# A change to a kernel

A Trainium2 kernel in raw Bass. Each change is traced through the code before it is run; then its result is given, and at the end why.

## The inputs

From the reference program:

~~~python
kernel_name = 'mk_seq_postln_d2_jaxref_r8_0a9ecb'
~~~

The reference program's inputs, by name, type and shape:

~~~text
L0_attn_hidden_states: float32 [8, 1024, 128]
L0_attn_ln_weight: float32 [128]
L0_attn_ln_bias: float32 [128]
L0_attn_k_weight: float32 [512, 128]
L0_attn_q_weight: float32 [512, 128]
L0_attn_bias: float32 [128]
L0_ffn_Wr: float32 [128, 8]
L0_ffn_br: float32 [8]
L0_ffn_W1: float32 [8, 128, 256]
L0_ffn_b1: float32 [8, 256]
L0_ffn_W2: float32 [8, 256, 128]
L0_ffn_b2: float32 [8, 128]
L1_attn_W_in: float32 [128, 512]
L1_attn_conv_w: float32 [256, 1, 4]
L1_attn_conv_b: float32 [256]
L1_attn_A_log: float32 [256, 16]
L1_attn_D: float32 [256]
L1_attn_W_x: float32 [256, 16]
L1_attn_W_dt: float32 [256, 256]
L1_attn_b_dt: float32 [256]
L1_attn_W_out: float32 [256, 128]
L1_ffn_Wg: float32 [128, 8]
L1_ffn_W1: float32 [8, 128, 512]
L1_ffn_W2: float32 [8, 512, 128]
~~~

## The kernel

This version passes the check below. Parts that the changes do not touch are left out, as marked.

~~~python
import math
from contextlib import ExitStack
import concourse.bass as bass
from concourse import mybir
CONSTS = 20
def build_layer_stack(
    nc: bass.Bass,
    x_in, ln_w, ln_b, k_w, q_w, l0_bias,
    wr, br, w1b, b1b, w2b, b2b,
    w_in, conv_w, conv_b, a_log, d_skip, w_x, w_dt, b_dt, w_out,
    wg, w1d, w2d,
    out,
):
    fp32, bf16, u32 = mybir.dt.float32, mybir.dt.bfloat16, mybir.dt.uint32
    ACT = mybir.ActivationFunctionType
    ALU = mybir.AluOpType
    AX = mybir.AxisListType.X
    P = 128
    NB, T, H = x_in.shape
    NT = T // P
    CH = 512
    NC_ = T // CH
    TPC = CH // P
    I = k_w.shape[0]
    NI = I // P
    E = wr.shape[1]
    FB = w1b.shape[2]
    NFB = FB // P
    DI = w_in.shape[1] // 2
    ND = DI // P
    NS = a_log.shape[1]
    TAPS = conv_w.shape[2]
    FD = w1d.shape[2]
    NFD = FD // P
    CAP = T // E
    SLOTS = E * CAP
    assert CAP == P and H == P and NC_ == 2
    HALF = 64
    S_MAX = 1.0 - 1e-6
    N2_SCALE = 2.0 ** 16
    RN_BIAS = 0.5 * math.log(N2_SCALE)
    slot_x = nc.dram_tensor("slot_x", (SLOTS, H), fp32, kind="Internal").ap()
    slot_y = nc.dram_tensor("slot_y", (SLOTS, H), fp32, kind="Internal").ap()
    ctx = ExitStack()
    with ctx:
        def sb(name, shape, dt=fp32):
            return ctx.enter_context(nc.sbuf_tensor(name, shape, dt))
        per, sems = {}, {}
        def sem(name, per_row=0):
            sems[name] = ctx.enter_context(nc.semaphore(name))
            per[name] = per_row
            return sems[name]
        def raised(name, b, k):
            return b * per[name] + k
        def need_rows(eng, name, b):
            if b:
                eng.wait_ge(sems[name], b * per[name])
        ident = sb("ident", [P, P])
        identb = sb("identb", [P, P], bf16)
        onesb = sb("onesb", [P, P], bf16)
        before = sb("before", [P, P], bf16)
# ... lines 62 to 72 left out
        w1b_s = sb("w1b_s", [P, E, FB])
        b1_s = sb("b1_s", [P, E, NFB])
        w2b_s = sb("w2b_s", [P, E, NFB, H])
        b2_p = sb("b2_p", [3 * E, 3, H], bf16)
        win_s = sb("win_s", [P, 2 * DI])
# ... lines 78 to 88 left out
        X = sb("X", [P, NT, H])
        XL = sb("XL", [P, NT, H])
        SQ = sb("SQ", [P, NT, H])
# ... lines 92 to 95 left out
        XD = sb("XD", [P, NT, H])
        YD = Y2
        LAST_LATE = NB - 3
        def x3(b):
            return X3[:, b % 2]
        def got(b):
            return X if b == LAST_LATE else XD
        def summed(b):
            return XL if b == LAST_LATE else Y2
        XT1 = sb("XT1", [P, T])
        XT2 = sb("XT2", [P, T])
        XDT = XT1[:, 0:SLOTS]
        SQA = XT2[:, :].rearrange("p (n h) -> p n h", n=NT)
        OT = SQ[:, :, :].rearrange("p (c r) h -> p c (r h)", c=NC_)
        WIDE = NC_ * NI * CH
        wide = sb("wide", [P, 3 * WIDE])
        def of_a(n):
            return wide[:, n * WIDE:(n + 1) * WIDE].rearrange("p (c i t) -> p c i t", c=NC_, i=NI)
        SC, L1, L2 = of_a(0), of_a(1), of_a(2)
        b2_f, b2_r = X3[0:3 * E, 0, 0, :], X3[0:3 * E, 0, 1, :]
        kn = wide[:, 0:NI * H].rearrange("p (n h) -> p n h", n=NI)
        N_H, N_A = 8, 4
        HS = wide[:, 0:N_H * T].rearrange("p (n t) -> p n t", n=N_H)
        dA = wide[:, N_H * T:(N_H + N_A) * T].rearrange("p (n t) -> p n t", n=N_A)
        hidden = sb("hidden", [P, 5, CH])
        HR, HG = hidden[:, 0:2, :], hidden[:, 2:5, :]
        g3 = sb("g3", [P, NT, 3, E], bf16)
        g3T = sb("g3T", [3 * E, T], bf16)
        XT3 = hidden[:, 0:2, :].rearrange("p a t -> p (a t)")
        XS = sb("XS", [P, ND, TAPS - 1 + T])
        YX = XS[:, :, TAPS - 1:]
        ZS = sb("ZS", [P, ND, T])
        XA = sb("XA", [P, ND, T])
        DT = sb("DT", [P, ND, T])
        SP_ = hidden[:, 0:4, :].rearrange("p a t -> p (a t)").rearrange("p (d t) -> p d t", d=ND)
        bsr = sb("bsr", [P, NT, NS])
        bs3 = sb("bs3", [P, NT, 3, NS], bf16)
        bs3T = sb("bs3T", [HALF + 3 * NS, CH], bf16)
        GE = SP_[:, 0, :].rearrange("p (k f s) -> p k f s", k=2, f=NFD)
        maskb = sb("maskb", [P, NT, E], bf16)
        put_i = sb("put_i", [P, NT], u32)
        get_i = sb("get_i", [P, 2, NT], u32)
        gk = sb("gk", [P, 2, NT])
        eps_a = sb("eps_a", [P, 1])
        eps_l = sb("eps_l", [P, 1])
# ... lines 141 to 145 left out
        def small(tag):
            shapes = {"bst": [P, NT, 6], "mv": [P, NT, 2], "nmr": [P, NT]}
            shapes.update({n_: [P, NT] for n_ in ("lnv", "rstd", "n2", "ln2", "rn", "m1", "m2", "ms", "w1", "w2",
                                                  "pos", "slot", "over")})
            shapes.update({n_: [P, NT, E] for n_ in ("lg", "t8a", "t8b", "oh1", "oh2", "ex")})
            return {n_: sb(n_ + tag, shape) for n_, shape in shapes.items()}
        S1, S2 = small("1"), small("2")
        n2, ln2, rn, ms = S1["n2"], S1["ln2"], S1["rn"], S1["ms"]
        PS = ctx.enter_context(nc.psum_tensor("PS", [P, 8, CH], fp32))
        Z0, GATE, ACC = 0, 2, 3
        def in_bank(k):
            return 4 + (k + 2) % 4
        SPR = 4
        g3T_ps = PS[:, 3, :].bitcast(bf16)
        bs3T_ps = PS[:, 5, :].bitcast(bf16)
        NJ = NC_ * E * NFB
        NK = ND * NS
        NY = NS - 1
        LEAD, EXTRA = 2, 0
        RESIDUAL_AT = 26
        D_AT, A_AT = 0, 7
        POOL_W, POOL_B, POOL_X = 18, 20, 26
        T2_SCALE = 2.0 / math.pi * (2.0 / math.pi) ** 0.125
        T2_BIAS = 0.5 * (2.0 / math.pi) ** 0.125
        for name, n in (
            ("x_loaded", 16), ("out_stored", 16),
            ("vA", 7), ("vB", 22), ("vC", 12), ("vD", 17), ("vN", 1),
            ("aA", 8), ("aB", 1), ("aC", 3), ("aD", 1),
            ("mvA_done", 2), ("mvB_done", 1), ("mvC_done", 1), ("mvD_done", 1),
            ("rstdA_done", 2), ("rstdB_done", 1), ("rstdC_done", 1), ("rstdD_done", 1),
            ("x1_done", 1), ("x2_done", 1), ("x3_done", 1), ("x4_done", 1),
            ("xh_done", 1), ("xbias_done", 1), ("nmrA_done", 1), ("nmrC_done", 1), ("nmrD_done", 1), ("xw_done", 1), ("xln_done", 1), ("sqA_done", 1),
            ("n2_done", 2), ("rn_done", 2), ("qn_done", 1), ("qT_ps_done", 2), ("qT_done", 2),
            ("s_ps_done", 4), ("clip_done", 4), ("logs_done", 2), ("dlog_done", 2), ("atan_done", 2),
            ("t4_done", 1), ("bpow_done", 2), ("xo_ps_done", 2), ("sqX_done", 2), ("yA_done", 1),
            ("x1T_ps_done", 2), ("x1T_done", 2), ("lgB_ps_done", 1), ("mB_done", 1), ("exB_done", 1),
            ("g3_done", 1), ("g3T_ps_done", 1), ("g3T_done", 1),
            ("z_ps_done", NJ), ("relu_done", NJ), ("gate_ps_done", 2 * E),
            ("hg_done", NJ), ("oB_acc_done", NJ), ("oT_done", 2), ("oB_ps_done", 2), ("yB_done", 1),
            ("x2T_ps_done", 2), ("x2T_done", 2), ("xs_ps_done", 4), ("z_in_ps_done", 4), ("xs_done", 4), ("zs_done", 4),
            ("silz_done", 1), ("conv_done", ND), ("xa_done", ND),
            ("dt_ps_done", 4), ("abs_done", 4), ("vrel_done", 4), ("sp_done", ND), ("dt_done", ND),
            ("bs_ps_done", 1), ("bs3_done", 1), ("bs3T_ps_done", 1), ("bs3T_done", 1),
            ("spread_done", NK), ("dA_done", NK), ("scan_done", NK), ("clear_done", NK), ("y_sum_done", ND * NY),
            ("yz_done", ND), ("oC_ps_done", 2), ("x2_kept", 1), ("yC_done", 1),
            ("x3T_ps_done", 2), ("x3T_done", 2), ("lgD_ps_done", 1), ("mD_done", 1), ("exD_done", 1),
            ("mask_done", 1), ("pos_ps_done", 1), ("put_done", 1), ("get_done", 1),
            ("scattered", 16 * NT), ("slots_loaded", 16), ("xdT_ps_done", 2), ("xdT_done", 2),
            ("g_ps_done", E), ("gelu_done", E), ("yD_ps_done", E), ("yD_done", 2), ("slots_stored", 16),
            ("gathered", 16 * NT), ("yF_done", 1),
        ):
            sem(name, n)
        consts_done = sem("consts_done")
        pe_sum_done = sem("pe_sum_done")
        weights_in = sem("weights_in")
        first_in = sem("first_in")
        setup_v = sem("setup_v")
        setup_a = sem("setup_a")
        setup_pe = sem("setup_pe")
        slots_zeroed = sem("slots_zeroed")
        N_FIRST, N_WEIGHTS = 7, 16 + 2 * E
        W_ALL = 16 * N_WEIGHTS
        block = ctx.enter_context(nc.Block())
        def need_apart(eng, name, b, k):
            eng.wait_ge(consts_done, CONSTS)
            eng.wait_ge(sems[name], raised(name, b, k))
        def scans_beside(j):
            before_j, after_j = (LEAD + n + min(n // 2, EXTRA) for n in (j, j + 1))
            return range(before_j, after_j)
        def on_pe(k, shared):
            return shared and k >= LEAD and k % 2 == 0 and k % NS != 0
        def pool_adds(k, shared):
            return sum(n % NS != 0 and not on_pe(n, shared) for n in range(max(k, k // NS * NS + 1) + 1))
        def pe_adds(k):
            return sum(on_pe(n, True) for n in range(k + 1))
        def per_tile(ap):
            return ap[:, :].unsqueeze(2).to_broadcast([P, NT, E])
        def per_row(ap):
            return ap[:, :].unsqueeze(1).to_broadcast([P, NT, H])
        def per_token(ap, n):
            return ap[:, :].unsqueeze(1).to_broadcast([P, NT, n])
        def flat(ap):
            return ap.rearrange("p a b -> p (a b)")
        def outs(i):
            if i < NB - 1:
                return (i - 2,) if i >= 2 else ()
            return (NB - 3, NB - 2) if i == NB - 1 else (NB - 1,)
        def schedule(part):
            def turn(i, has_a, has_b, has_c, has_c1, has_d):
                a, b, c1 = i + 2, i + 1, i + 1
                late = i - 1 if 1 <= i <= LAST_LATE + 1 else None
                inline = i if i > LAST_LATE else None
                if has_a:
                    part("load_x", a)
                if i == -2:
                    part("setup_rest", None)
                part("mix_and_scan", b if has_b else None, i if has_c else None, a if has_a else None, outs(i))
                if late is not None:
                    part("d_load", late)
                if has_a:
# ... lines 246 to 358 left out
            def load_rest():
                for dst, src in loads:
                    sp.dma_start(dst, src, allow_slow_non_contiguous=True).then_inc(weights_in, 16)
                sp.wait_ge(consts_done, 1)
                sp.dma_start(slot_x.rearrange("(e p) d -> p e d", p=P), XD[:, :, :]).then_inc(slots_zeroed, 16)
                sp.wait_ge(slots_zeroed, 16)
            def part(what, b, c=None, a=None, d=()):
                if what == "setup_rest":
                    load_rest()
                elif what == "load_x":
                    need_rows(sp, "yA_done", b)
                    sp.dma_start(X[:, :, :],
                                 x_in[b:b + 1, :, :].rearrange("o (k p) d -> p (o k) d", p=P))\
                        .then_inc(sems["x_loaded"], 16)
                elif what == "d_load":
                    sp.wait_ge(sems["scattered"], raised("scattered", b, 16 * NT))
                    if b == LAST_LATE + 1:
                        sp.wait_ge(sems["xdT_ps_done"], raised("xdT_ps_done", b - 1, 2))
                    elif b:
                        sp.wait_ge(sems["yF_done"], raised("yF_done", b - 1, 1))
                    sp.dma_start(XD[:, :, :], slot_x.rearrange("(e p) d -> p e d", p=P))\
                        .then_inc(sems["slots_loaded"], 16)
                elif what == "d_ffn":
                    if b:
                        sp.wait_ge(sems["gathered"], raised("gathered", b - 1, 16 * NT))
                    sp.wait_ge(sems["yD_done"], raised("yD_done", b, 2))
                    sp.dma_start(slot_y.rearrange("(e p) d -> p e d", p=P), YD[:, :, :])\
                        .then_inc(sems["slots_stored"], 16)
                elif what == "mix_and_scan":
                    for d1 in d:
                        sp.wait_ge(sems["x4_done"], raised("x4_done", d1, 1))
                        sp.dma_start(out[d1:d1 + 1, :, :].rearrange("o (k p) d -> p (o k) d", p=P),
                                     summed(d1)[:, :, :]).then_inc(sems["out_stored"], 16)
# ... lines 392 to 394 left out
        def _(pool):
            g = nc.gpsimd
            n = 0
            def const(ins):
                nonlocal n
                n += 1
                ins.then_inc(consts_done, 1)
                pool.wait_ge(consts_done, n)
            const(g.memset(XD[:, :, :], 0.0))
            const(g.memset(ident[:, :], 0.0))
# ... lines 405 to 416 left out
                const(g.affine_select(out=sel_bs[:, :], in_=sel_bs[:, :], compare_op=ALU.not_equal, fill=1.0,
                                      base=-at, pattern=[[-1, NS]], channel_multiplier=1))
            const(g.iota(first[:, :], pattern=[[-1, E]], base=E, channel_multiplier=0,
                         allow_small_or_imprecise_dtypes=True))
            const(g.iota(base128[:, :], pattern=[[CAP, E]], base=0, channel_multiplier=0,
                         allow_small_or_imprecise_dtypes=True))
            const(g.memset(XS[:, :, 0:TAPS - 1], 0.0))
            assert n == CONSTS
            pool.wait_ge(first_in, 16 * N_FIRST)
            def add_state(c, k, shared=False):
                d, n_ = k // NS, k % NS
                if n_ == 0 or on_pe(k, shared):
                    return
                pool.wait_ge(sems["clear_done"], raised("clear_done", c, k + 1))
                if n_ > 1:
                    pool.wait_ge(sems["y_sum_done"], raised("y_sum_done", c, pool_adds(k, shared) - 1))
                g.tensor_tensor(out=YX[:, d, :], in0=YX[:, d, :], in1=HS[:, k % N_H, :], op=ALU.add)\
                    .then_inc(sems["y_sum_done"], 1)
            def affine(a, n):
                pool.wait_ge(sems["xh_done"], raised("xh_done", a, 1))
                if n == 0:
                    g.tensor_tensor(out=XL[:, :, :], in0=XL[:, :, :], in1=per_row(lnw_bc), op=ALU.mult)\
                        .then_inc(sems["xw_done"], 1)
                elif n == 1:
                    pool.wait_ge(sems["xw_done"], raised("xw_done", a, 1))
                    g.tensor_tensor(out=XL[:, :, :], in0=XL[:, :, :], in1=per_row(lnb_bc), op=ALU.add)\
                        .then_inc(sems["xln_done"], 1)
                else:
                    g.tensor_tensor(out=X[:, :, :], in0=X[:, :, :], in1=per_row(bias_bc), op=ALU.add)\
                        .then_inc(sems["xbias_done"], 1)
            def part(what, b, c=None, a=None, d=()):
                if what == "mix_and_scan":
                    for k in range(LEAD, NK):
                        if c is not None:
                            add_state(c, k, b is None)
                        if a is not None and k in (POOL_W, POOL_B, POOL_X):
                            affine(a, (POOL_W, POOL_B, POOL_X).index(k))
                elif what == "scan_ahead":
                    for k in c:
                        add_state(b, k)
                elif what == "c_delta":
                    d = c
                    pool.wait_ge(sems["sp_done"], raised("sp_done", b, d + 1))
                    pool.wait_ge(sems["vrel_done"], raised("vrel_done", b, NC_ * (d + 1)))
                    g.tensor_tensor(out=DT[:, d, :], in0=DT[:, d, :], in1=SP_[:, d, :], op=ALU.add)\
                        .then_inc(sems["dt_done"], 1)
                elif what == "d_slots":
                    pool.wait_ge(sems["put_done"], raised("put_done", b, 1))
                    if b:
                        pool.wait_ge(sems["slots_loaded"], raised("slots_loaded", b - 1, 16))
                    g.tensor_tensor(out=held_p[:, b:b + 1], in0=bias_bc[:, 0:1], in1=bias_bc[:, 0:1], op=ALU.add)
                    for t in range(NT):
                        g.indirect_dma_start(
                            out=slot_x, out_offset=bass.IndirectOffsetOnAxis(ap=put_i[:, t:t + 1], axis=0),
                            in_=x3(b)[:, t, :], in_offset=None, bounds_check=SLOTS - 1, oob_is_err=False)\
                            .then_inc(sems["scattered"], 16)
                elif what == "d_get":
                    pool.wait_ge(sems["slots_stored"], raised("slots_stored", b, 16))
                    pool.wait_ge(sems["get_done"], raised("get_done", b, 1))
                    g.tensor_tensor(out=held_p[:, NB + b:NB + b + 1], in0=bias_bc[:, 0:1], in1=bias_bc[:, 0:1], op=ALU.add)
                    for t in range(NT):
                        g.indirect_dma_start(
                            out=got(b)[:, t, :], out_offset=None, in_=slot_y,
                            in_offset=bass.IndirectOffsetOnAxis(ap=get_i[:, b % 2, t:t + 1], axis=0))\
                            .then_inc(sems["gathered"], 16)
            schedule(part)
        @block.scalar
        def _(act):
            s = nc.scalar
            LOG_EXP = "natural_log_exp_and_others"
            def inv_root(dst, tmp, src, scale, bias, out_bias, step, b, k):
                s.activation(tmp, src, ACT.Ln, bias=bias, scale=scale).then_inc(sems[step], 1)
                act.wait_ge(sems[step], raised(step, b, k))
                return s.activation(dst, tmp, ACT.Exp, bias=out_bias, scale=-0.5)
            s.preload_act_table_set(LOG_EXP)
            act.wait_ge(first_in, 16 * N_FIRST)
# ... lines 493 to 498 left out
            act.wait_ge(setup_pe, 1)
            s.activation(knT[:, :], PS[:, 6, :], ACT.Copy).then_inc(setup_a, 1)
            def rstd(small, block_name, b, k, eps, step_k):
                act.wait_ge(sems[f"mv{block_name}_done"], raised(f"mv{block_name}_done", b, k))
                inv_root(small["rstd"][:, :], small["lnv"][:, :], small["mv"][:, :, 1], 1.0, eps[:, 0:1], 0.0,
                         f"a{block_name}", b, step_k).then_inc(sems[f"rstd{block_name}_done"], 1)
            def norm_out(small, dst, src, block_name, b, n, done):
                act.wait_ge(sems[f"nmr{block_name}_done"], raised(f"nmr{block_name}_done", b, 1))
                for t in range(2 * n, 2 * n + 2) if n is not None else range(NT):
                    ins = s.activation(dst[:, t, :], src[:, t, :], ACT.Identity,
                                       bias=small["nmr"][:, t:t + 1], scale=small["rstd"][:, t:t + 1])
                if n is None or n == 3:
                    ins.then_inc(sems[done], 1)
            def unit_rows(a, n):
                act.wait_ge(sems["rn_done"], raised("rn_done", a, 1))
                for t in range(2 * n, 2 * n + 2):
                    ins = s.activation(XL[:, t, :], XL[:, t, :], ACT.Copy, scale=rn[:, t:t + 1])
                if n == 3:
                    ins.then_inc(sems["qn_done"], 1)
            def copy_turned(dst, bank, b, ps_name, done):
                for c in range(NC_):
                    act.wait_ge(sems[ps_name], raised(ps_name, b, c + 1))
                    s.activation(dst[:, c * CH:(c + 1) * CH], PS[:, bank + c, :], ACT.Copy)\
                        .then_inc(sems[done], 1)
            def decay(c, k):
                d, n_ = k // NS, k % NS
                if n_ == 0:
                    act.wait_ge(sems["dt_done"], raised("dt_done", c, d + 1))
                if k >= N_A:
                    act.wait_ge(sems["scan_done"], raised("scan_done", c, k - N_A + 1))
                s.activation(dA[:, k % N_A, :], DT[:, d, :], ACT.Exp, scale=nega[:, d, n_:n_ + 1])\
                    .then_inc(sems["dA_done"], 1)
            def square(b, n):
                if n == 0:
                    act.wait_ge(sems["atan_done"], raised("atan_done", b, 2))
                    s.activation(L1[:, 0], SC[:, 0], ACT.Square, bias=t2_bias[:, 0:1], scale=T2_SCALE)\
                        .then_inc(sems["aA"], 1)
                elif n == 1:
                    act.wait_ge(sems["aA"], raised("aA", b, 5))
                    s.activation(L2[:, 0], L1[:, 0], ACT.Square).then_inc(sems["t4_done"], 1)
                elif n == 2:
                    s.activation(L1[:, 1], SC[:, 1], ACT.Square, bias=t2_bias[:, 0:1], scale=T2_SCALE)\
                        .then_inc(sems["aA"], 1)
            def part(what, b, c=None, a=None, d=()):
                if what == "setup_rest_done":
                    act.wait_ge(weights_in, W_ALL)
                    s.activation(nega[:, :, :], nega[:, :, :], ACT.Exp).then_inc(setup_a, 1)
                elif what == "mix_and_scan":
                    if c is not None:
                        act.wait_ge(sems["dt_done"], raised("dt_done", c, ND))
                    for j in range(NJ):
                        if b is not None:
                            e, f = j // NFB % E, j % NFB
                            act.wait_ge(sems["z_ps_done"], raised("z_ps_done", b, j + 1))
                            if j >= 2:
                                act.wait_ge(sems["hg_done"], raised("hg_done", b, j - 1))
                            s.activation(HR[:, j % 2, :], PS[:, Z0 + j % 2, :], ACT.Relu,
                                         bias=b1_s[:, e, f:f + 1]).then_inc(sems["relu_done"], 1)
                            if j == E * NFB + 1:
                                copy_acc(b, 0)
                        if c is not None:
                            for k in scans_beside(j):
                                if k + 2 < NK:
                                    decay(c, k + 2)
                        if c is not None and j == RESIDUAL_AT:
                            if d:
                                act.wait_ge(sems["out_stored"], raised("out_stored", d[-1], 16))
                            s.activation(Y2[:, :, :], X2[:, :, :], ACT.Copy).then_inc(sems["x2_kept"], 1)
                        for n, d1 in enumerate(d):
                            if j == D_AT + 10 * n + 8:
                                rstd(S2, "D", d1, 1, eps_l, 1)
                        if a is not None and j == A_AT + 4:
                            rstd(S1, "A", a, 1, eps_a, 1)
                        for n, d1 in enumerate(d):
                            if 0 <= j - D_AT - 10 * n - 10 < 4:
                                norm_out(S2, summed(d1), summed(d1), "D", d1, j - D_AT - 10 * n - 10, "x4_done")
                        if a is not None and 0 <= j - A_AT - 6 < 4:
                            norm_out(S1, XL, X, "A", a, j - A_AT - 6, "xh_done")
                        if a is not None and j == A_AT + 17:
                            act.wait_ge(sems["xln_done"], raised("xln_done", a, 1))
                            s.activation(SQA, XL[:, :, :], ACT.Square).then_inc(sems["sqA_done"], 1)
                        if a is not None and j == A_AT + 19:
                            act.wait_ge(sems["n2_done"], raised("n2_done", a, 1))
                            inv_root(rn[:, :], ln2[:, :], n2[:, :], N2_SCALE, 0.0, rnb[:, 0:1], "aA", a, 2)\
                                .then_inc(sems["rn_done"], 1)
                        if a is not None and 0 <= j - A_AT - 20 < 4:
                            unit_rows(a, j - A_AT - 20)
                    if b is not None:
                        copy_acc(b, 1)
                elif what == "scan_ahead":
# ... lines 589 to 633 left out
                elif what == "b_route":
                    act.wait_ge(sems["g3T_ps_done"], raised("g3T_ps_done", b, 1))
                    s.activation(g3T[:, :], g3T_ps[0:3 * E, :], ACT.Copy).then_inc(sems["g3T_done"], 1)
                elif what == "c_turn":
                    copy_turned(XT2, 6, b, "x2T_ps_done", "x2T_done")
# ... lines 639 to 692 left out
            def copy_acc(b, h):
                act.wait_ge(sems["oB_acc_done"], raised("oB_acc_done", b, E * NFB * (h + 1)))
                s.activation(OT[:, h, :], PS[:, ACC, :], ACT.Copy).then_inc(sems["oT_done"], 1)
            schedule(part)
        @block.vector
        def _(dve):
            v = nc.vector
            count = {}
            def step(ins, name, b):
                count[name] = count.get(name, 0) + 1
                ins.then_inc(sems[name], 1)
                dve.wait_ge(sems[name], raised(name, b, count[name]))
            def norm_in(small, src, block_name, b, tiles=range(NT)):
                for t in tiles:
                    ins = v.bn_stats(small["bst"][:, t, :], src[:, t, :])
                if tiles.stop < NT:
                    return
                step(ins, "vN" if block_name == "D" else "v" + block_name, b)
                v.memset(held[:, :], 0.0)
                for t in range(NT):
                    ins = v.bn_aggr(small["mv"][:, t, :], small["bst"][:, t, :])
                ins.then_inc(sems[f"mv{block_name}_done"], 1)
            def norm_out(small, dst, src, block_name, b, k, done, tiles=range(NT)):
                dve.wait_ge(sems[f"rstd{block_name}_done"], raised(f"rstd{block_name}_done", b, k))
                for t in tiles:
                    ins = v.tensor_scalar(dst[:, t, :], src[:, t, :], small["mv"][:, t, 0:1],
                                          small["rstd"][:, t:t + 1], ALU.subtract, ALU.mult)
                if tiles.stop == NT:
                    ins.then_inc(sems[done], 1)
            def largest(S, mx, name, b):
                step(v.tensor_reduce(mx[:, :], S["lg"][:, :, :], AX, ALU.max), name, b)
            def first_place(S, mx, oh, name, b):
                step(v.tensor_tensor(out=S["t8a"][:, :, :], in0=S["lg"][:, :, :], in1=per_tile(mx), op=ALU.is_equal),
                     name, b)
                step(v.tensor_tensor(out=S["t8b"][:, :, :], in0=S["t8a"][:, :, :], in1=per_token(first, E),
                                     op=ALU.mult), name, b)
                step(v.tensor_reduce(S["ms"][:, :], S["t8b"][:, :, :], AX, ALU.max), name, b)
                step(v.tensor_tensor(out=oh[:, :, :], in0=S["t8b"][:, :, :], in1=per_tile(S["ms"]), op=ALU.is_equal),
                     name, b)
            def split3(dst, rest, src, name, b):
                step(v.tensor_copy(dst[0], src), name, b)
                step(v.tensor_tensor(out=rest, in0=src, in1=dst[0], op=ALU.subtract), name, b)
                step(v.tensor_copy(dst[1], rest), name, b)
                step(v.tensor_tensor(out=rest, in0=rest, in1=dst[1], op=ALU.subtract), name, b)
                return v.tensor_copy(dst[2], rest)
# ... lines 738 to 763 left out
            def gate_z(c, d, shared):
                dve.wait_ge(sems["y_sum_done"], raised("y_sum_done", c, pool_adds(NS * d + NS - 1, shared)))
                if shared:
                    dve.wait_ge(pe_sum_done, pe_adds(NS * d + NS - 1))
                    v.tensor_tensor(out=YX[:, d, :], in0=YX[:, d, :], in1=flat(PS[:, 2 * d:2 * d + 2, :]),
                                    op=ALU.add).then_inc(setup_v, 1)
                    dve.wait_ge(setup_v, 10 + d)
                v.tensor_tensor(out=YX[:, d, :], in0=YX[:, d, :], in1=ZS[:, d, :], op=ALU.mult)\
                    .then_inc(sems["yz_done"], 1)
            def scan(c, k, shared=False):
                if k < NK:
                    dve.wait_ge(sems["dA_done"], raised("dA_done", c, k + 1))
                    dve.wait_ge(sems["spread_done"], raised("spread_done", c, k + 1))
                    if k >= N_H:
                        if on_pe(k - N_H, shared):
                            dve.wait_ge(pe_sum_done, pe_adds(k - N_H))
                        else:
                            dve.wait_ge(sems["y_sum_done"], raised("y_sum_done", c, pool_adds(k - N_H, shared)))
                    bank = SPR + 2 * (k % 2)
                    v.tensor_tensor_scan(HS[:, k % N_H, :], dA[:, k % N_A, :],
                                         flat(PS[:, bank:bank + 2, :]), 0.0, ALU.mult, ALU.add)\
                        .then_inc(sems["scan_done"], 1)
                if k == NS + NS // 2:
                    gate_z(c, 0, shared)
            def clear(c, k):
                dve.wait_ge(sems["scan_done"], raised("scan_done", c, k + 1))
                if k or c:
                    dve.wait_ge(sems["clear_done"], raised("clear_done", c, k))
                d = k // NS
                if k % NS == 0:
                    v.scalar_tensor_tensor(out=YX[:, d, :], in0=XA[:, d, :], scalar=dsk[:, d:d + 1],
                                           in1=HS[:, k % N_H, :], op0=ALU.mult, op1=ALU.add)\
                        .then_inc(sems["clear_done"], 1)
                else:
                    v.memset(clear_of[:, :], 0.0).then_inc(sems["clear_done"], 1)
            def minus_mean(small, block_name, b):
                dve.wait_ge(sems[f"rstd{block_name}_done"], raised(f"rstd{block_name}_done", b, 1))
                v.scalar_tensor_tensor(out=small["nmr"][:, :], in0=small["mv"][:, :, 0], scalar=-1.0,
                                       in1=small["rstd"][:, :], op0=ALU.mult, op1=ALU.mult)\
                    .then_inc(sems[f"nmr{block_name}_done"], 1)
            def d_out(d, n):
                if n < 4:
                    dve.wait_ge(sems["gathered"], raised("gathered", d, 16 * NT))
                    for t in range(2 * n, 2 * n + 2):
                        ins = v.scalar_tensor_tensor(out=summed(d)[:, t, :], in0=got(d)[:, t, :],
                                                     scalar=gk[:, d % 2, t:t + 1],
                                                     in1=x3(d)[:, t, :], op0=ALU.mult, op1=ALU.add)
                    if n == 3:
                        ins.then_inc(sems["yF_done"], 1)
# ... lines 813 to 816 left out
                    minus_mean(S2, "D", d)
            def a_norm(a, n):
                if n < 4:
                    dve.wait_ge(sems["x_loaded"], raised("x_loaded", a, 16))
                    norm_in(S1, X, "A", a, range(2 * n, 2 * n + 2))
                elif n == 5:
                    minus_mean(S1, "A", a)
                elif n == 18:
                    dve.wait_ge(sems["sqA_done"], raised("sqA_done", a, 1))
                    step(v.tensor_reduce(ms[:, :], SQA, AX, ALU.add), "vA", a)
                    v.tensor_scalar(n2[:, :], ms[:, :], 1e-24, None, ALU.max).then_inc(sems["n2_done"], 1)
            def part(what, b, c=None, a=None, d=()):
                if what == "setup_rest_done":
                    setup_rest()
                elif what == "mix_and_scan":
                    for j in range(NJ):
                        if c is not None:
                            scan(c, scans_beside(j)[0], b is None)
                        if b is not None:
                            dve.wait_ge(sems["gate_ps_done"], raised("gate_ps_done", b, j // NFB + 1))
                            dve.wait_ge(sems["relu_done"], raised("relu_done", b, j + 1))
                            if j >= 3:
                                dve.wait_ge(sems["oB_acc_done"], raised("oB_acc_done", b, j - 2))
                            v.tensor_tensor(out=HG[:, j % 3, :], in0=HR[:, j % 2, :], in1=PS[:, GATE, :],
                                            op=ALU.mult).then_inc(sems["hg_done"], 1)
                        if c is not None:
                            for k in scans_beside(j)[1:]:
                                scan(c, k, b is None)
                            if j == NJ - 1:
                                gate_z(c, ND - 1, b is None)
                        for n, d1 in enumerate(d):
                            if D_AT + 10 * n <= j < D_AT + 10 * n + 10:
                                d_out(d1, j - D_AT - 10 * n)
                        if a is not None and j >= A_AT:
                            a_norm(a, j - A_AT)
                        if c is not None and scans_beside(j)[-1] < NK:
                            clear(c, scans_beside(j)[-1])
                        for n, d1 in enumerate(d):
                            if j == D_AT + 10 * n + 9:
                                assert count.pop("vN") == per["vN"]
                elif what == "scan_ahead":
                    for k in c:
                        scan(b, k)
# ... lines 860 to 873 left out
                elif what == "b_out" and c == 0:
                    for h in range(NC_):
                        dve.wait_ge(sems["oB_ps_done"], raised("oB_ps_done", b, h + 1))
                        x = flat(X1[:, TPC * h:TPC * (h + 1), :])
                        ins = v.tensor_tensor(out=x, in0=PS[:, h, :], in1=x, op=ALU.add)
                    ins.then_inc(sems["yB_done"], 1)
                elif what == "b_out" and c == 1:
                    dve.wait_ge(sems["yB_done"], raised("yB_done", b, 1))
                    norm_in(S1, X1, "B", b)
                elif what == "b_out":
# ... lines 884 to 897 left out
                elif what == "a_mix":
                    for h in (c,):
                        if h == 0:
                            dve.wait_ge(sems["t4_done"], raised("t4_done", b, 1))
                        else:
                            dve.wait_ge(sems["aA"], raised("aA", b, 6))
                            step(v.tensor_tensor(out=L2[:, h], in0=L1[:, h], in1=L1[:, h], op=ALU.mult), "vA", b)
                        step(v.tensor_tensor(out=L2[:, h], in0=L2[:, h], in1=L2[:, h], op=ALU.mult), "vA", b)
                        v.scalar_tensor_tensor(out=L1[:, h], in0=SC[:, h], scalar=math.pi / 4, in1=L2[:, h],
                                               op0=ALU.add, op1=ALU.mult).then_inc(sems["bpow_done"], 1)
                elif what == "a_out" and c == 0:
                    for h in range(NC_):
# ... lines 910 to 986 left out
                elif what == "d_route":
# ... lines 988 to 995 left out
                    step(v.tensor_tensor(out=S["t8a"][:, :, :], in0=S["oh1"][:, :, :], in1=per_token(base128, E),
                                         op=ALU.mult), m, b)
                    step(v.tensor_reduce(S["slot"][:, :], S["t8a"][:, :, :], AX, ALU.add), m, b)
                elif what == "d_slots":
                    S, m = S2, "vD"
                    dve.wait_ge(sems["pos_ps_done"], raised("pos_ps_done", b, 1))
                    step(v.tensor_tensor(out=S["t8b"][:, :, :], in0=S["oh1"][:, :, :],
                                         in1=PS[:, 5, 0:NT * E].rearrange("p (t e) -> p t e", e=E),
                                         op=ALU.mult), m, b)
                    step(v.tensor_reduce(S["pos"][:, :], S["t8b"][:, :, :], AX, ALU.add), m, b)
                    v.tensor_tensor(out=S["slot"][:, :], in0=S["slot"][:, :], in1=S["pos"][:, :], op=ALU.add)
                    step(v.tensor_scalar(S["over"][:, :], S["pos"][:, :], float(CAP), None, ALU.is_ge), m, b)
                    step(v.scalar_tensor_tensor(out=S["ms"][:, :], in0=S["over"][:, :], scalar=float(SLOTS),
                                                in1=S["slot"][:, :], op0=ALU.mult, op1=ALU.add), m, b)
                    if b:
                        dve.wait_ge(sems["scattered"], raised("scattered", b - 1, 16 * NT))
# ... lines 1012 to 1014 left out
                elif what == "d_gate":
# ... lines 1016 to 1018 left out
                    step(v.reciprocal(S["w1"][:, :], S["w1"][:, :]), m, b)
                    step(v.tensor_scalar(S["w2"][:, :], S["over"][:, :], -1.0, 1.0, ALU.mult, ALU.add), m, b)
                    step(v.tensor_tensor(out=gk[:, b % 2, :], in0=S["w1"][:, :], in1=S["w2"][:, :], op=ALU.mult), m, b)
                    assert count.pop("vD") == per["vD"]
            schedule(part)
        @block.tensor
        def _(pe):
# ... lines 1026 to 1033 left out
            def turn(b, src, bank, done, wait_name, wait_k):
                pe.wait_ge(sems[wait_name], raised(wait_name, b, wait_k))
                for t in range(NT):
                    h, r = t // TPC, t % TPC
                    ins = m.transpose(PS[:, bank + h, r * P:(r + 1) * P], src[:, t, :], ident[:, :])
                    if r == TPC - 1:
                        ins.then_inc(sems[done], 1)
            def logits(b, xT, w, bank, xT_done, done):
                pe.wait_ge(sems[xT_done], raised(xT_done, b, 2))
                for t in range(NT):
                    ins = m.matmul(PS[:, bank, t * E:(t + 1) * E], xT[:, t * P:(t + 1) * P], w[:, :],
                                   start=True, stop=True)
                ins.then_inc(sems[done], 1)
            def up(b, j):
                h, e, f = j // (E * NFB), j // NFB % E, j % NFB
                if j >= 2:
                    pe.wait_ge(sems["relu_done"], raised("relu_done", b, j - 1))
                m.matmul(PS[:, Z0 + j % 2, :], w1b_s[:, e, f * P:(f + 1) * P], XT1[:, h * CH:(h + 1) * CH],
                         start=True, stop=True).then_inc(sems["z_ps_done"], 1)
            def gate(b, j):
                h, e = j // (E * NFB), j // NFB % E
                if j:
                    pe.wait_ge(sems["hg_done"], raised("hg_done", b, j))
                m.matmul(PS[:, GATE, :], sel_gate[:, e:e + 1].to_broadcast([3 * E, P]), g3T[:, h * CH:(h + 1) * CH],
                         start=True, stop=True).then_inc(sems["gate_ps_done"], 1)
            def down(b, j):
                h, e, f = j // (E * NFB), j // NFB % E, j % NFB
                if j % (E * NFB) == 0:
                    if h:
                        pe.wait_ge(sems["oT_done"], raised("oT_done", b, h))
                    for i in range(3):
                        m.matmul(PS[:, ACC, :], b2_p[:, i, :], g3T[:, h * CH:(h + 1) * CH],
                                 start=(i == 0), stop=False)
                pe.wait_ge(sems["hg_done"], raised("hg_done", b, j + 1))
                m.matmul(PS[:, ACC, :], w2b_s[:, e, f, :], HG[:, j % 3, :],
                         start=False, stop=(j % (E * NFB) == E * NFB - 1)).then_inc(sems["oB_acc_done"], 1)
            def spread(c, k):
                if k >= 2:
                    pe.wait_ge(sems["scan_done"], raised("scan_done", c, k - 1))
                for h in range(NC_):
                    rows = slice(HALF * h, HALF * h + 3 * NS)
                    ins = m.matmul(PS[:, SPR + 2 * (k % 2) + h, :],
                                   sel_bs[rows, k % NS:k % NS + 1].to_broadcast([3 * NS, P]), bs3T[rows, :],
                                   start=True, stop=True)
                ins.then_inc(sems["spread_done"], 1)
            def spread_ahead(c, k, shared=False):
                if k + 1 < NK:
                    spread(c, k + 1)
                done = k - 1
                if done < NK and on_pe(done, shared):
                    pe.wait_ge(sems["scan_done"], raised("scan_done", c, done + 1))
                    d = done // NS
                    peers = [n for n in range(NS * d, NS * (d + 1)) if on_pe(n, True)]
                    for h in range(NC_):
                        ins = m.matmul(PS[:, 2 * d + h, :], ident[:, :], HS[:, done % N_H, h * CH:(h + 1) * CH],
                                       start=(done == peers[0]), stop=(done == peers[-1]))
                    ins.then_inc(pe_sum_done, 1)
            def part(what, b, c=None, a=None, d=()):
# ... lines 1092 to 1094 left out
                elif what == "mix_and_scan":
                    if b is not None:
                        pe.wait_ge(sems["g3T_done"], raised("g3T_done", b, 1))
                        gate(b, 0)
                    for j in range(NJ):
                        if b is not None:
                            if j + 1 < NJ:
                                up(b, j + 1)
                        if c is not None and len(scans_beside(j)) > 1:
                            spread_ahead(c, scans_beside(j)[0], b is None)
                        if b is not None and j >= 2:
                            down(b, j - 2)
                            if j % NFB == 0:
                                gate(b, j)
                        if c is not None:
                            spread_ahead(c, scans_beside(j)[-1], b is None)
                    if b is not None:
                        down(b, NJ - 2)
                        down(b, NJ - 1)
                elif what == "scan_ahead":
                    if c.start == 0:
# ... lines 1116 to 1129 left out
                elif what == "b_turn_back":
                    for h in range(NC_):
                        pe.wait_ge(sems["oT_done"], raised("oT_done", b, h + 1))
                        for r in range(TPC):
                            ins = m.transpose(PS[:, h, r * P:(r + 1) * P], OT[:, h, r * P:(r + 1) * P],
                                              ident[:, :])
                        ins.then_inc(sems["oB_ps_done"], 1)
                elif what == "a_turn":
                    need_rows(pe, "oT_done", b)
# ... lines 1139 to 1243 left out
_INS = [
# ... lines 1245 to 1249 left out
_OUTS = [((8, 1024, 128), "float32")]
def kernel(**inputs):
# ... lines 1252 to 1257 left out
    for name in _INS:
        a = _np.ascontiguousarray(inputs[name])
        arrays[f"in_{name}_dram"] = a
        args.append(nc.dram_tensor(f"in_{name}_dram", a.shape, _mybir.dt.from_np(a.dtype), kind="ExternalInput").ap())
    for i, (shape, dtype) in enumerate(_OUTS):
        dt = _mybir.dt.from_np(_np.dtype(dtype))
        args.append(nc.dram_tensor(f"out_{i}_dram", shape, dt, kind="ExternalOutput").ap())
# ... lines 1265 to 1269 left out
~~~

## The check

Each version is built for the chip and then run in the instruction-level simulator with its race detector on. The run must end, and the outputs must be finite and agree with the reference within bounds. A version can fail by a data race, a semaphore race, a deadlock, NaN or inf, wrong values, a read of memory that it has not written, or a refusal by the build. The simulator fills memory that was never written with NaN and refuses most reads of bytes that still belong to an earlier tile. The race detector takes semaphore waits and drains, with what follows from them, as order. Queue order serves between TensorE's matmuls and transposes, except in the row-tile case below; on another engine it does not order a compute instruction's write after an earlier compute instruction's read, whatever the distance. It also counts as data races, when nothing orders them, two engines on one PSUM bank and 32-partition quadrant, reads included; two matmuls from different row tiles of one tiling mode into one bank and quadrant; and two Pool instructions in which different Q7 cores both read or both write the same 16 partitions, the cores being counted from each operand's start partition. A wait on an engine's compute instruction covers its earlier compute instructions. Most reads of SBUF or PSUM bytes last written under another tensor's name are refused, padding included.

## Change 1, to the kernel above

~~~diff
--- before.py
+++ after.py
@@ -119,6 +119,7 @@
         dA = wide[:, N_H * T:(N_H + N_A) * T].rearrange("p (n t) -> p n t", n=N_A)
         hidden = sb("hidden", [P, 5, CH])
         HR, HG = hidden[:, 0:2, :], hidden[:, 2:5, :]
+        gate_sb = sb("gate_sb", [P, CH])
         g3 = sb("g3", [P, NT, 3, E], bf16)
         g3T = sb("g3T", [3 * E, T], bf16)
         XT3 = hidden[:, 0:2, :].rearrange("p a t -> p (a t)")
@@ -181,7 +182,7 @@
             ("x1T_ps_done", 2), ("x1T_done", 2), ("lgB_ps_done", 1), ("mB_done", 1), ("exB_done", 1),
             ("g3_done", 1), ("g3T_ps_done", 1), ("g3T_done", 1),
             ("z_ps_done", NJ), ("relu_done", NJ), ("gate_ps_done", 2 * E),
-            ("hg_done", NJ), ("oB_acc_done", NJ), ("oT_done", 2), ("oB_ps_done", 2), ("yB_done", 1),
+            ("hg_done", NJ - NJ // 4), ("hg_pool_done", NJ // 4), ("gate_sb_done", NJ // 4), ("oB_acc_done", NJ), ("oT_done", 2), ("oB_ps_done", 2), ("yB_done", 1),
             ("x2T_ps_done", 2), ("x2T_done", 2), ("xs_ps_done", 4), ("z_in_ps_done", 4), ("xs_done", 4), ("zs_done", 4),
             ("silz_done", 1), ("conv_done", ND), ("xa_done", ND),
             ("dt_ps_done", 4), ("abs_done", 4), ("vrel_done", 4), ("sp_done", ND), ("dt_done", ND),
@@ -209,6 +210,12 @@
         def need_apart(eng, name, b, k):
             eng.wait_ge(consts_done, CONSTS)
             eng.wait_ge(sems[name], raised(name, b, k))
+        def by_pool(j):
+            return j % 4 == 3
+        def need_gated(eng, b, n):
+            eng.wait_ge(sems["hg_done"], raised("hg_done", b, n - n // 4))
+            if b or n >= 4:
+                eng.wait_ge(sems["hg_pool_done"], raised("hg_pool_done", b, n // 4))
         def scans_beside(j):
             before_j, after_j = (LEAD + n + min(n // 2, EXTRA) for n in (j, j + 1))
             return range(before_j, after_j)
@@ -432,6 +439,13 @@
                     pool.wait_ge(sems["y_sum_done"], raised("y_sum_done", c, pool_adds(k, shared) - 1))
                 g.tensor_tensor(out=YX[:, d, :], in0=YX[:, d, :], in1=HS[:, k % N_H, :], op=ALU.add)\
                     .then_inc(sems["y_sum_done"], 1)
+            def gated(b, j):
+                pool.wait_ge(sems["gate_sb_done"], raised("gate_sb_done", b, j // 4 + 1))
+                pool.wait_ge(sems["relu_done"], raised("relu_done", b, j + 1))
+                if j >= 3:
+                    pool.wait_ge(sems["oB_acc_done"], raised("oB_acc_done", b, j - 2))
+                g.tensor_tensor(out=HG[:, j % 3, :], in0=HR[:, j % 2, :], in1=gate_sb[:, :], op=ALU.mult)\
+                    .then_inc(sems["hg_pool_done"], 1)
             def affine(a, n):
                 pool.wait_ge(sems["xh_done"], raised("xh_done", a, 1))
                 if n == 0:
@@ -446,9 +460,11 @@
                         .then_inc(sems["xbias_done"], 1)
             def part(what, b, c=None, a=None, d=()):
                 if what == "mix_and_scan":
-                    for k in range(LEAD, NK):
-                        if c is not None:
+                    for k in range(LEAD, NK + 2):
+                        if c is not None and k < NK:
                             add_state(c, k, b is None)
+                        if b is not None and by_pool(k - 1):
+                            gated(b, k - 1)
                         if a is not None and k in (POOL_W, POOL_B, POOL_X):
                             affine(a, (POOL_W, POOL_B, POOL_X).index(k))
                 elif what == "scan_ahead":
@@ -549,9 +565,14 @@
                     for j in range(NJ):
                         if b is not None:
                             e, f = j // NFB % E, j % NFB
+                            if by_pool(j):
+                                if b or j >= 4:
+                                    act.wait_ge(sems["hg_pool_done"], raised("hg_pool_done", b, j // 4))
+                                act.wait_ge(sems["gate_ps_done"], raised("gate_ps_done", b, j // NFB + 1))
+                                s.activation(gate_sb[:, :], PS[:, GATE, :], ACT.Copy).then_inc(sems["gate_sb_done"], 1)
                             act.wait_ge(sems["z_ps_done"], raised("z_ps_done", b, j + 1))
                             if j >= 2:
-                                act.wait_ge(sems["hg_done"], raised("hg_done", b, j - 1))
+                                need_gated(act, b, j - 1)
                             s.activation(HR[:, j % 2, :], PS[:, Z0 + j % 2, :], ACT.Relu,
                                          bias=b1_s[:, e, f:f + 1]).then_inc(sems["relu_done"], 1)
                             if j == E * NFB + 1:
@@ -832,7 +853,7 @@
                     for j in range(NJ):
                         if c is not None:
                             scan(c, scans_beside(j)[0], b is None)
-                        if b is not None:
+                        if b is not None and not by_pool(j):
                             dve.wait_ge(sems["gate_ps_done"], raised("gate_ps_done", b, j // NFB + 1))
                             dve.wait_ge(sems["relu_done"], raised("relu_done", b, j + 1))
                             if j >= 3:
@@ -1053,7 +1074,7 @@
             def gate(b, j):
                 h, e = j // (E * NFB), j // NFB % E
                 if j:
-                    pe.wait_ge(sems["hg_done"], raised("hg_done", b, j))
+                    need_gated(pe, b, j)
                 m.matmul(PS[:, GATE, :], sel_gate[:, e:e + 1].to_broadcast([3 * E, P]), g3T[:, h * CH:(h + 1) * CH],
                          start=True, stop=True).then_inc(sems["gate_ps_done"], 1)
             def down(b, j):
@@ -1064,7 +1085,7 @@
                     for i in range(3):
                         m.matmul(PS[:, ACC, :], b2_p[:, i, :], g3T[:, h * CH:(h + 1) * CH],
                                  start=(i == 0), stop=False)
-                pe.wait_ge(sems["hg_done"], raised("hg_done", b, j + 1))
+                need_gated(pe, b, j + 1)
                 m.matmul(PS[:, ACC, :], w2b_s[:, e, f, :], HG[:, j % 3, :],
                          start=False, stop=(j % (E * NFB) == E * NFB - 1)).then_inc(sems["oB_acc_done"], 1)
             def spread(c, k):
~~~

### Trace

1. The diff, hunk by hunk.
- New SBUF tensor `gate_sb`, [P, CH] fp32, 2 KiB per partition.
- `hg_done` per row becomes `NJ - NJ // 4`; new semaphores `hg_pool_done` and `gate_sb_done`, `NJ // 4` each.
- New helpers `by_pool(j)` (j % 4 == 3) and `need_gated(eng, b, n)`.
- Pool gains `gated(b, j)`: reads HR and `gate_sb`, writes HG.
- Pool's loop becomes `range(LEAD, NK + 2)` and calls `gated(b, k - 1)`.
- ACT at j % 4 == 3 copies `PS[:, GATE, :]` (bank 2) to `gate_sb`; its relu wait becomes `need_gated(act, b, j - 1)`.
- DVE skips j % 4 == 3.
- PE's `gate` and `down` use `need_gated`.

2. Sizes. The output is 8 x 1024 x 128, so T=1024, NC_=2, CAP=128, E=8. SP_ views 4*512 columns as ND rows of T, so ND=2. `gate_ps_done` has 2*E=16 per row and is raised at each j % NFB == 0. The visible constants (RESIDUAL_AT 26, scan index j+2, guards against NK) fit NFB=2, NJ=32 and NS=16, NK=32. EXTRA=0 makes `scans_beside(j)` the single index j+2.

3. Are the counts right? The items among 0..n-1 with j % 4 == 3 number n//4. n=3 gives hg 3, pool 0; n=4 gives 3 and 1; n=32 gives 24 and 8. Those equal the per-row values 24 and 8. Pool's k runs 2..33, so k-1 runs 1..32 and hits 3, 7, ..., 31: eight calls. `gate_sb_done` waits j//4+1, 1 to 8. Each semaphore is raised by one engine only, so no wait can be met by a different increment among the printed lines.

4. HG and HR. At j=3 Pool writes HG slot 0 after `oB_acc_done` 1, that is after down(0) read it. At j=7 it writes slot 1 after count 5, past down(4), which used slot 1. At j=31, slot 1 again, count 29, past down(28). ACT's relu at j=5 rewrites HR slot 1 only after `need_gated(act, b, 4)`, which includes pool item 3. PE's `down(b, 3)` waits `need_gated(pe, b, 4)`: pool count 1. These accesses are closed.

5. `gate_sb`: who writes it before the first read? ACT's copy at j=3, whole [P, 512], and Pool waits `gate_sb_done` 1. The rewrite at j=7 waits `hg_pool_done` 1, and in row 1 at j=3 it waits raised(1, 0)=8. Both directions are ordered. Operands: Pool touches only HR, HG and `gate_sb`, all SBUF, which respects the rule in the Trainium skill's PSUM page that GpSimd cannot touch PSUM. The SBUF total cannot be formed from the printed lines; growth is 2 KiB.

6. Can the queues lock up? Pool at k=4 does `add_state(c, 4)`, waiting `clear_done` 5, which DVE raises at the end of its j=2, before anything needs pool item 3. PE's gate(4) needs item 3, which needs relu 4, `gate_sb_done` 1 and `oB_acc_done` 1; all come from ACT j=3 and PE j=2. Middle: `affine(a, 0)` at k=18 waits `xh_done`, raised by ACT at j=16; ACT's relu at 16 needs item 14 and earlier, and Pool did item 15 at k=16. ACT at j=24 waits `xln_done`, given by Pool at k=20 after gated(19). Last: gated(31) at k=32 waits `oB_acc_done` 29, from PE's down(28) at j=30. No cycle appears.

7. Bank 2 has a new reader. Which waits stand between ACT's copy and DVE's reads of the same bank? NFB=2 makes items 2 and 3 share one gate matmul, gate(b, 2). First row, b=0, in queue order:
- PE: gate(0, 2) after hg_done 2; it raises `gate_ps_done` to 2.
- ACT j=2: relu into HR slot 0, `relu_done` 3.
- DVE j=2: waits `gate_ps_done` 2 and `relu_done` 3, then `v.tensor_tensor(... in1=PS[:, GATE, :])`, raises `hg_done` to 3.
- ACT j=3: the pool wait is skipped (`if b or j >= 4`); it waits `gate_ps_done` raised(0, 2)=2, then `s.activation(gate_sb[:, :], PS[:, GATE, :], ACT.Copy)`.

8. Does anything order DVE's item 2 read before that copy? `gate_ps_done` 2 follows hg items 0 and 1, not item 2. ACT's `need_gated(act, b, 2)` at j=3 is placed after the copy, and even it asks for `hg_done` 2 only. The z_ps wait also comes after the copy. Is the reverse order present? DVE item 2 waits on relu 3, issued before the copy, so the copy does not precede it either. Nothing closes the pair.

9. Could other work between ACT's j=2 and j=3 supply it? The turn with b=0 at i=-1 has no c, since `has_c` belongs to i (schedule is partly left out); even with c, decay(c, 6) waits only for `scan_done` 3, the scan with k=2, which DVE issued at j=0. `rstd` for A is at j=11, and D's at j=8. None falls here. DVE item 2 and ACT copy 3 both become ready soon after relu 3, on all 128 partitions of bank 2.

10. Is it the same at later places? At j=7, `hg_pool_done` 1 covers item 3 and `gate_ps_done` 4 covers items up to 5; DVE's item 6 read of bank 2 is again unordered. At j=31 item 30 is the open one. If NFB were 4, items 0..3 would share a gate matmul and still item 2 would be open. So the finding does not hang on NFB=2.

11. Do two reads matter? The PSUM page of the Trainium skill says two engines on one bank and quadrant collide, a ScalarE read with a VectorE read included, and the check counts reads too. Against PE the new read is closed: gate(b, 4) waits `hg_pool_done` 1, which follows `gate_sb_done`.

12. Weighing. Counts, HG/HR reuse, `gate_sb` and the queues hold. The bank 2 pair, ACT copy at j=3 against DVE multiply at j=2, is unordered in the first row and in every group of four. The forecast is that the race detector reports a PSUM bank conflict before any value is compared.

Verdict before the run: it fails with a data race (chance of passing: 4 in 100).

### Result

The version failed with a data race.

~~~text
PsumBankConflict: PSUM bank conflict (core 0): DVE READ(PS) and the earlier Activation READ(PS) both use PSUM bank 2, partitions 0-31, and nothing orders them: the earlier instruction is Activation instruction #53 and engine DVE is only synchronized with Activation instructions through #52.
Prior Instruction I-1789 : ACT Activation wait:S[gate_ps_done]>=2 out=[dt.float32@gate_sb_set:[[512, 128], [1, 512]]] in=[dt.float32@PS_set+1024:[[4096, 128], [1, 512]], 0, 1, 0] func=ActivationFunctionType.Copy  update:S[gate_sb_done]++1
Current Instruction I-5091 : DVE TensorTensor wait:S[relu_done]>=3 out=[dt.float32@hidden_set+2048:[[2560, 128], [1, 512]]] in=[dt.float32@hidden_set:[[2560, 128], [1, 512]], dt.float32@PS_set+1024:[[4096, 128], [1, 512]]] op=AluOpType.mult  update:S[hg_done]++1
~~~

## Trying a fix

Steps 7 and 8 found this fault: in PSUM bank 2, Activation's copy after `gate_ps_done` >= 2 (j=3) and DVE's multiply after `relu_done` >= 3 (item 2) are unordered. The copy must first wait for items 0 to j-1; one `need_gated(act, b, j)` mends every group.

~~~diff
--- before.py
+++ after.py
@@ -567,6 +567,5 @@
                             e, f = j // NFB % E, j % NFB
                             if by_pool(j):
-                                if b or j >= 4:
-                                    act.wait_ge(sems["hg_pool_done"], raised("hg_pool_done", b, j // 4))
+                                need_gated(act, b, j)
                                 act.wait_ge(sems["gate_ps_done"], raised("gate_ps_done", b, j // NFB + 1))
                                 s.activation(gate_sb[:, :], PS[:, GATE, :], ACT.Copy).then_inc(sems["gate_sb_done"], 1)
~~~

At j=3 the copy now waits `hg_done` 3, which includes item 2; at j=31 it waits 24 and pool count 7. The old pool wait is kept inside the helper. DVE's next read of bank 2 follows a gate matmul that waits for the Pool item. DVE item j-1 needs only relu j, issued earlier by ACT, and `oB_acc_done` j-3, so no cycle appears. Left-out uses of `hg_done` or `hidden` remain the main risk. Chance of passing: 88 in 100.

The patched version passed the check.

The run confirms the order between copy and multiply, not behaviour on a chip, where the patched version was not run. This cures the fault. ACT's copy and relu j no longer overlap DVE's item j-1; copying after the relu, behind this wait, would also order them and spare the relu. "needs only relu j" is false: item j-1 also waits `gate_ps_done` and DVE's earlier queue. At j=31 `down(b, 31)`, not the next row's gate, waits for the Pool item.

## Why change 1 failed

The rule that decides is in the check: two engines on one PSUM bank and quadrant need an order, reads included. Before the change DVE alone read the gate's product in this loop, and PE's `gate`, except at j=0, waited for every earlier item of the row.

The Trainium skill's PSUM page measured ScalarE and VectorE reads colliding there, with error 1004 and mostly wrong data, so results on a chip would be harmed when the two overlap.

The trace in hindsight. The forecast was right, and step 8 decided it on the facts of step 7; the message bears out both waits named there. Step 2 inferred NFB, NS and NK from the constants; the message's wait value agrees with NFB=2 and does not settle NS and NK. Step 9 rested in part on the left-out schedule. The freedom from deadlock argued in step 6 is supported by the patched version, which ran to its end with one more wait before each copy. The SBUF space left open in step 5 sufficed, since the failing version was built and reached the simulator.

To carry over. When one consumer of a PSUM bank is moved to another engine, check that the new engine's read is ordered with the remaining engine's reads of that bank in the same 32-partition quadrants, not only with the matmul that fills it and the next one that overwrites it.
